# Reordering of the attention prologue: PSUM bank assignment, split K and V projections, input load split and Pool setup order

A Trainium2 kernel in raw Bass, reviewed for correctness before it was run.

## The reference

~~~python
import numpy as np
import jax
import jax.numpy as jnp
def _softmax(x, axis=-1):
    return jax.nn.softmax(x, axis=axis)
def _gelu(x):
    return jax.nn.gelu(x, approximate=True)
def _silu(x):
    return jax.nn.silu(x)
def _sigmoid(x):
    return jax.nn.sigmoid(x)
def _layernorm(x, axis=-1, eps=1e-05):
    m = jnp.mean(x, axis=axis, keepdims=True)
    v = jnp.var(x, axis=axis, keepdims=True)
    return (x - m) / jnp.sqrt(v + eps)
def _scatter_add(tgt, idx, src, axis=0):
    return tgt.at[idx].add(src)
def _segment_sum(src, seg, n):
    return jax.ops.segment_sum(src, seg, n)
kernel_name = 'mk_xattn_ffn_d1_seqx_r8_c1fb85'
def setup_inputs(seed: int=0):
    np.random.seed(seed)
    _w = jnp.asarray
    def _rec_inputs():
        import jax
        import jax.numpy as jnp
        _rk = jax.random.key(seed)
        x = 7.22e-05 + 1 * jax.random.normal(jax.random.fold_in(_rk, 1), (32, 64, 128), jnp.float32)
        _lenS = 64 - jax.random.randint(jax.random.fold_in(_rk, 7), (32,), 0, max(1, 64 // 4) + 1, jnp.int32)
        _lenS2 = 64 - jax.random.randint(jax.random.fold_in(_rk, 8), (32,), 0, max(1, 64 // 4) + 1, jnp.int32)
        _ctx_768P = jax.random.normal(jax.random.fold_in(_rk, 11), (32, 16, 96), jnp.float32)
        _ctx_768c = jax.random.dirichlet(jax.random.fold_in(_rk, 511), 0.3 * jnp.ones((16,), jnp.float32), (32, 64))
        _ctx_768t = jnp.einsum('bsk,bkd->bsd', _ctx_768c, _ctx_768P)
        _ctx_768t = _ctx_768t * jax.lax.rsqrt(jnp.mean(jnp.square(_ctx_768t)) + 1e-12) * 0.953939
        ctx_768 = -0.000191848 + 0.999787 * (_ctx_768t + 0.3 * jax.random.normal(jax.random.fold_in(_rk, 611), (32, 64, 96), jnp.float32))
        return (x, ctx_768)
    x, ctx_768 = _rec_inputs()
    def _L0_xattn_setup():
        import jax, jax.numpy as jnp
        import numpy as np
        Q_DIM = 128
        KV_DIM = 96
        HEADS = 16
        DK = Q_DIM // HEADS
        key = jax.random.key(seed)
        ks = jax.random.split(key, 6)
        B, T_q, T_kv = (4, 256, 256)
        s_q = 1.0 / np.sqrt(Q_DIM)
        s_kv = 1.0 / np.sqrt(KV_DIM)
        return {'q_tokens': jax.random.normal(ks[0], (B, T_q, Q_DIM), jnp.float32), 'kv_tokens': jax.random.normal(ks[1], (B, T_kv, KV_DIM), jnp.float32), 'Wq': jax.random.normal(ks[2], (Q_DIM, Q_DIM), jnp.float32) * s_q, 'Wk': jax.random.normal(ks[3], (Q_DIM, KV_DIM), jnp.float32) * s_kv, 'Wv': jax.random.normal(ks[4], (Q_DIM, KV_DIM), jnp.float32) * s_kv, 'Wo': jax.random.normal(ks[5], (Q_DIM, Q_DIM), jnp.float32) * s_q}
    _L0_xattn_all = _L0_xattn_setup()
    _L0_xattn_in = {k: v for k, v in _L0_xattn_all.items() if k in ('Wq', 'Wk', 'Wv', 'Wo')}
    del _L0_xattn_all
    def _L0_ffn_setup():
        import jax, jax.numpy as jnp
        import numpy as np
        B, S, D, E, F = (2, 256, 128, 8, 512)
        key = jax.random.key(seed)
        ks = jax.random.split(key, 4)
        return {'hidden_states': jax.random.normal(ks[0], (B, S, D), dtype=jnp.float32), 'Wr': jax.random.normal(ks[1], (D, E), dtype=jnp.float32) * (1.0 / np.sqrt(D)), 'W1': jax.random.normal(ks[2], (E, D, F), dtype=jnp.float32) * (1.0 / np.sqrt(D)), 'b1': jnp.zeros((E, F), dtype=jnp.float32), 'W2': jax.random.normal(ks[3], (E, F, D), dtype=jnp.float32) * (1.0 / np.sqrt(F)), 'b2': jnp.zeros((E, D), dtype=jnp.float32)}
    _L0_ffn_all = _L0_ffn_setup()
    _L0_ffn_in = {k: v for k, v in _L0_ffn_all.items() if k in ('Wr', 'W1', 'b1', 'W2', 'b2')}
    del _L0_ffn_all
    return {'x': x, 'ctx_768': ctx_768, 'L0_xattn_Wq': _L0_xattn_in['Wq'], 'L0_xattn_Wk': _L0_xattn_in['Wk'], 'L0_xattn_Wv': _L0_xattn_in['Wv'], 'L0_xattn_Wo': _L0_xattn_in['Wo'], 'L0_ffn_Wr': _L0_ffn_in['Wr'], 'L0_ffn_W1': _L0_ffn_in['W1'], 'L0_ffn_b1': _L0_ffn_in['b1'], 'L0_ffn_W2': _L0_ffn_in['W2'], 'L0_ffn_b2': _L0_ffn_in['b2']}
def reference(x, ctx_768, L0_xattn_Wq, L0_xattn_Wk, L0_xattn_Wv, L0_xattn_Wo, L0_ffn_Wr, L0_ffn_W1, L0_ffn_b1, L0_ffn_W2, L0_ffn_b2):
    import jax
    import jax.numpy as jnp
    def _L0_xattn_ref(q_tokens, kv_tokens, Wq, Wk, Wv, Wo):
        import jax, jax.numpy as jnp
        import numpy as np
        Q_DIM = 128
        KV_DIM = 96
        HEADS = 16
        DK = Q_DIM // HEADS
        B, T_q, _ = q_tokens.shape
        T_kv = kv_tokens.shape[1]
        q = q_tokens @ Wq.T
        k = kv_tokens @ Wk.T
        v = kv_tokens @ Wv.T
        q = q.reshape(B, T_q, HEADS, DK).transpose(0, 2, 1, 3)
        k = k.reshape(B, T_kv, HEADS, DK).transpose(0, 2, 1, 3)
        v = v.reshape(B, T_kv, HEADS, DK).transpose(0, 2, 1, 3)
        scale = 1.0 / jnp.sqrt(jnp.asarray(DK, q.dtype))
        attn = jnp.einsum('bhqd,bhkd->bhqk', q, k) * scale
        attn = jax.nn.softmax(attn, axis=-1)
        out = jnp.einsum('bhqk,bhkd->bhqd', attn, v)
        out = out.transpose(0, 2, 1, 3).reshape(B, T_q, Q_DIM)
        return out @ Wo.T
    def _L0_ffn_ref(hidden_states, Wr, W1, b1, W2, b2):
        import jax, jax.numpy as jnp
        import numpy as np
        B, S, D, E, F = (2, 256, 128, 8, 512)
        b, s, d = hidden_states.shape
        e = Wr.shape[1]
        x = hidden_states.reshape(b * s, d)
        router_logits = x @ Wr
        router_probs = jax.nn.softmax(router_logits, axis=-1)
        expert_idx = jnp.argmax(router_probs, axis=-1)
        p_max = jnp.max(router_probs, axis=-1, keepdims=True)
        def expert_mlp(w1, bb1, w2, bb2):
            h = jax.nn.gelu(x @ w1 + bb1, approximate=False)
            return h @ w2 + bb2
        outs = jax.vmap(expert_mlp)(W1, b1, W2, b2)
        onehot = jax.nn.one_hot(expert_idx, e, dtype=x.dtype)
        next_states = jnp.einsum('te,etd->td', onehot, outs)
        out = p_max * next_states
        return out.reshape(b, s, d)
    x = x + _L0_xattn_ref(_layernorm(x, axis=-1), ctx_768, L0_xattn_Wq, L0_xattn_Wk, L0_xattn_Wv, L0_xattn_Wo)
    x = x + _L0_ffn_ref(_layernorm(x, axis=-1), L0_ffn_Wr, L0_ffn_W1, L0_ffn_b1, L0_ffn_W2, L0_ffn_b2)
    return x
_drawn_inputs = setup_inputs
def setup_inputs(seed=0):
    import zlib
    import numpy as np
    out = dict(_drawn_inputs(seed))
    spreads = {'L0_ffn_b1': (0.0, 0.355), 'L0_ffn_b2': (0.0, 0.1)}
    factors = {}
    for name, (base, spread) in spreads.items():
        noise = np.random.default_rng([zlib.crc32(name.encode()), seed]).standard_normal(out[name].shape)
        drawn = base * np.exp(spread * noise) if base else spread * noise
        out[name] = jnp.asarray(drawn.astype(out[name].dtype))
    for name, factor in factors.items():
        out[name] = (out[name] * factor).astype(out[name].dtype)
    return out
~~~

## The kernel before

This version passed the check below.

Parts that the change does not touch are left out, as marked.

~~~python
import numpy as np
from contextlib import ExitStack
import concourse.bass as bass
from concourse import mybir
from concourse.alu_op_type import AluOpType as ALU
B, S, D = 32, 64, 128
KV = 96
H = 16
DK = D // H
E, F = 8, 512
P = 128
TOK = B * S
TILES = TOK // P
GROUPS = 4
GB = B // GROUPS
GT = TILES // GROUPS
GC = TOK // GROUPS
HP = H // 2
C = HP // 2
VC = 2 * DK + 2
FC = F // P
RW = D + 4
MEAN, VAR, RSTD, TOP = D, D + 1, D + 2, D + 3
SLOTS = TILES
CODES = E * SLOTS
JOBS = TILES + E - 1
JC = JOBS + 1
EARLY = TILES - 4
BY_ACT = 10
EPS = 1e-5
KV_PARTS = {"wk": D, "wv": D, "ctx_t": TOK}
CONST_PARTS = {"ident": P, "wq": D, "wo": D, "wr": E, "parity": 2, "own_pair": 2, "first": E, "token1": TILES, "count_up": P, "earlier": E, "tile_of": 1}
CONST16_PARTS = {"tri": P, "position": P, "code_row": CODES}
NOWHERE = 4095
def build(nc, a):
    f32, f16, i32, u32 = mybir.dt.float32, mybir.dt.float16, mybir.dt.int32, mybir.dt.uint32
    ACT, AX = mybir.ActivationFunctionType, mybir.AxisListType
    ds = bass.ds
    ctx = ExitStack()
    with ctx:
        def sb(name, shape, dt=f32):
            return ctx.enter_context(nc.sbuf_tensor(name, shape, dt))
        def sem(name):
            return ctx.enter_context(nc.semaphore(name))
# ... lines 45 to 106 left out
        distance = k_diag[:, 1, 0:BY_ACT * P].rearrange("p (t n) -> p t n", n=P)
        where_code = k_diag[:, 0, TILES * P // 2:TILES * P].bitcast(f16).rearrange("p (t n) -> p t n", n=CODES)
        cnt_i = sb("cnt_i", [P, 2, E], i32)
        ends = sb("ends", [P, E])
# ... lines 111 to 113 left out
        NG = 6
        FIRST = 5
        TURNS = (JOBS - FIRST - 2) // NG
        JW = -(-(NG + 3) // 4) * 4
# ... lines 118 to 127 left out
        OWN = 3
        gathered = sb("gathered", [P, JOBS, RW])
        xf = sb("xf", [P, 2, D])
        xf_t = sb("xf_t", [D, 2, P])
        hid_t = k_diag[:, 2, 0:2 * F].rearrange("p (k n) -> p k n", k=2)
        yb = sb("yb", [P, 2, D])
        res = sb("res", [P, NG, D])
        bank = [ctx.enter_context(nc.psum_tensor(f"bank{i}", [P, 512], f32)) for i in range(8)]
        x_mid = nc.dram_tensor("x_mid", [TOK, RW], f32, kind="Internal").ap()
        const16_in, const_in, ffn_in = sem("const16_in"), sem("const_in"), sem("ffn_in")
        ctx_in = [sem("ctx_in0"), sem("ctx_in1")]
        x_in = [sem("x_in0"), sem("x_in1")]
        still_set, zero_set, filled = sem("still_set"), sem("zero_set"), sem("filled")
        zeroed = [sem("zeroed0"), sem("zeroed1"), sem("zeroed2")]
        v_fixed, k0_placed = sem("v_fixed"), sem("k0_placed")
        stats_done, moments_done, rstd1_in, rstd1_done, xn_done = (
            sem("stats_done"), sem("moments_done"), sem("rstd1_in"), sem("rstd1_done"), sem("xn_done"))
        k_done, v_done, xt_done, q_done = sem("k_done"), sem("v_done"), sem("xt_done"), sem("q_done")
        k_out, v_out0, v_out1, xt_out, q_out = (
            sem("k_out"), sem("v_out0"), sem("v_out1"), sem("xt_out"), sem("q_out"))
        k_diag_in = [sem("k_diag_in0"), sem("k_diag_in1")]
        v_now_done = sem("v_now_done")
# ... lines 150 to 195 left out
                    do_job(q, n)
            at_start(0, FIRST + TURNS * NG)
            for n in range(FIRST + TURNS * NG, JOBS):
                do_job(0, n)
        def got_of(n):
            return got[n if n < OWN else OWN + (n - OWN) % NG]
        def gathers_by(q, n):
            return 1 if n < OWN else q + (n - OWN) // NG + 1
        def experts_of(engine, q, n):
            turn, m0 = (0, 0) if n == 0 else ((n - FIRST) // NG + 1, n - 2)
            _, e = nc.values_load_multi_w_load_instructions(
                job_i[0:1, ds((q + turn) * JW, NG + 3)], engines=[engine], min_val=0, max_val=E - 1,
                skip_runtime_bounds_check_because="they are counts, so not negative, and the minimum with E - 1 is taken")
            return {m0 + i: e[i] for i in range(NG + 3)}
        def at(i, n):
            return isinstance(i, int) and i == n
        LAG_XM, LAG_X2T, LAG_ROUTE, LAG_ROW = 3, 4, 5, 6
        PEEL, ATT_END = LAG_ROW, TILES + LAG_ROW
        KV_BANKS = ((0, 3), (1, 4), (2, 5), (7, 6))
        XT_BANKS = (0, 7, 5, 7)
        Q_BANKS = (1, 7, 5, 5)
        def place_v(g, m, half, par):
            n = g * GB + m
            dst = v_diag[half * S:(half + 1) * S, n:n + GB - 1:2, :, par, half * DK:(half + 1) * DK]
            src = bank[KV_BANKS[g][1]][m * S:(m + 1) * S, :].rearrange("p (t c m h d) -> p t c m h d", t=GT, m=2, h=2, d=DK)[:, :, :, half, par, :]
            return dst, src
        def keep_clock(n):
            for _ in range(n):
                nc.tensor.matmul(bank[6][:, :], still[:, 0:P], still[:, :], start=True, stop=True)
        block = ctx.enter_context(nc.Block())
        @block.sync
        def _(sp):
            xr = a["x"].rearrange("p (t d) -> p t d", d=D)
            sp.dma_start(kv_in[:, 0:2 * D + GC], a["kv_in"][:, 0:2 * D + GC]).then_inc(ctx_in[0], 16)
            sp.dma_start(consts[:, :], a["consts"]).then_inc(const_in, 16)
            sp.dma_start(rows[:, 0:2 * GT, 0:D], xr[:, 0:2 * GT, :]).then_inc(x_in[0], 16)
            sp.dma_start(kv_in[:, 2 * D + GC:], a["kv_in"][:, 2 * D + GC:]).then_inc(ctx_in[1], 16)
            sp.dma_start(rows[:, 2 * GT:, 0:D], xr[:, 2 * GT:, :]).then_inc(x_in[1], 16)
            def place_k(g0, g1, s):
                for hp in range(HP):
                    r = slice(hp * 2 * DK, (hp + 1) * 2 * DK)
                    c = slice(g0 * GC, g1 * GC)
                    sp.dma_start(k_diag[r, hp, c], k_t[r, c]).then_inc(s, 16)
            sp.wait_ge(k_out, 1)
            sp.wait_ge(zeroed[1], 1)
            place_k(1, 2, k_diag_in[0])
            sp.dma_start(consts16[:, :], a["consts16"]).then_inc(const16_in, 16)
            sp.wait_ge(k_out, GROUPS - 1)
            sp.wait_ge(zeroed[2], HP)
            place_k(2, GROUPS, k_diag_in[1])
            sp.dma_start(b2[:, :], a["b2"].partition_broadcast(P)).then_inc(ffn_in, 16)
            sp.dma_start(w1[:, :], a["w1"]).then_inc(ffn_in, 16)
            sp.dma_start(w2[:, :], a["w2"]).then_inc(ffn_in, 16)
            mid = x_mid.rearrange("(t p) w -> p t w", p=P)
            with sp.Fori(0, TILES) as t:
                sp.wait_ge(row_kept, t + 1)
                sp.wait_ge(row_done, t + 1)
                sp.dma_start(mid[:, ds(t, 1), :], rows[:, ds(t, 1), :]).then_inc(rows_out, 16)
        @block.tensor
        def _(pe):
            mm = nc.tensor.matmul
            def project_kv(g):
                k_bank, v_bank = KV_BANKS[g]
                mm(bank[k_bank][:, :], wk[:, :], ctx_t[:, g * GC:(g + 1) * GC], start=True, stop=True).then_inc(k_done, 1)
                for i in range(GT):
                    t = g * GT + i
                    last = mm(bank[v_bank][:, i * D:(i + 1) * D], ctx_t[:, t * P:(t + 1) * P], wv[:, :], start=True, stop=True)
                last.then_inc(v_done, 1)
            def transpose_xn(g):
                b = XT_BANKS[g]
                pe.wait_ge(xn_done, (g + 1) * GT)
                for i in range(GT):
                    last = nc.tensor.transpose(bank[b][:, i * P:(i + 1) * P], xn[:, g * GT + i, :], ident[:, :])
                last.then_inc(xt_done, 1)
            def project_q(g):
                pe.wait_ge(xt_out, g + 1)
                mm(bank[Q_BANKS[g]][:, :], wq[:, :], q_t[:, g * GC:(g + 1) * GC], start=True, stop=True).then_inc(q_done, 1)
            def v_moved(groups):
                pe.wait_ge(v_out0, 4 * groups)
                pe.wait_ge(v_out1, 4 * groups)
            pe.wait_ge(still_set, 1)
            keep_clock(8)
            pe.wait_ge(ctx_in[0], 16)
            project_kv(0)
            pe.wait_ge(ctx_in[1], 16)
            project_kv(1)
            pe.wait_ge(const_in, 16)
            pe.wait_ge(k0_placed, 6)
            transpose_xn(0)
            project_kv(2)
            pe.wait_ge(k_out, 1)
            project_q(0)
            project_kv(3)
            def project_later(p, half):
                if at(p, 0) and half == 1:
                    pe.wait_ge(k_out, GROUPS - 1)
                    transpose_xn(1)
                if at(p, 1) and half == 0:
                    project_q(1)
                if at(p, 1) and half == 1:
                    v_moved(3)
                    transpose_xn(2)
                if at(p, 2) and half == 0:
                    project_q(2)
                    pe.wait_ge(q_out, 2)
                    transpose_xn(3)
                    v_moved(GROUPS)
                if at(p, 2) and half == 1:
                    pe.wait_ge(xt_out, 4)
                if at(p, 3) and half == 0:
                    pe.wait_ge(q_out, 3)
                    project_q(3)
                if at(p, 4) and half == 0:
                    pe.wait_ge(q_out, 4)
            def half_step(p, j):
                b = 2 * p + j
                if valid(b, B):
                    pe.wait_ge(q_par_done, b + 1)
                    mm(bank[j][:, :], q_par[:, j, :, :], k_diag[:, :, ds(b * S, S)], start=True, stop=True).then_inc(s_done, 1)
                if at(p, 0) and j == 1:
                    pe.wait_ge(k_out, 2)
                if at(p, 1) and j == 0:
                    v_moved(2)
                if valid(b - 1, B):
                    pe.wait_ge(sub_done, b)
                    for c in range(C):
                        last = nc.tensor.transpose(bank[3 - j][:, c * P:(c + 1) * P], s_sub[:, 1 - j, c * P:(c + 1) * P], ident[:, :])
                    last.then_inc(st_done, 1)
                if valid(b - 2, B):
                    pe.wait_ge(exp_done, b - 1)
                    if j == 0:
                        after(pe, o_done, p - 1)
                    else:
                        pe.wait_ge(v_now_done, p)
                    for c in range(C):
                        for m in range(2):
                            n = 2 * c + m
                            last = mm(bank[4][j * S:(j + 1) * S, n * VC:(n + 1) * VC], p_t[:, j, n * S:(n + 1) * S],
                                      v_now[:, c, m, :] if j else v_diag[:, ds(b - 2, 1), c, m, :], start=True, stop=True)
                    last.then_inc(pv_done, 1)
            def iteration(p):
                if at(p, GT):
                    pe.wait_ge(k_diag_in[0], HP * 16)
                if at(p, PEEL - 1):
# ... lines 340 to 348 left out
                if valid(p - LAG_ROUTE, TILES):
                    pe.wait_ge(x2t_out, p - LAG_ROUTE + 1)
                    if not valid(p - 3, TILES):
                        pe.wait_ge(logit_done, p - LAG_ROUTE)
                    mm(bank[7][:, P:P + E], xn2_t[:, :], wr[:, :], start=True, stop=True).then_inc(route_done, 1)
                if valid(p - LAG_X2T, TILES):
                    pe.wait_ge(xn2_done, p - LAG_X2T + 1)
# ... lines 356 to 358 left out
                if valid(p - 2, TILES):
                    pe.wait_ge(ot_out, p - 1)
                    after(pe, logit_done, p - LAG_ROUTE + 1)
                    mm(bank[7][:, 0:D], o_t[:, :], wo[:, :], start=True, stop=True).then_inc(proj_done, 1)
                if at(p, TILES):
                    count(0, EARLY)
            def count(t0, t1):
                pe.wait_ge(onehot_done, 1 if t0 == 0 else 2)
                out = bank[0][:, 0:(TILES + 1) * E].rearrange("p (t e) -> p t e", e=E)
                last_t = TILES - 1
                mm(out[:, t0:t1, :], tri[:, :], onehot[:, t0:t1, :], start=t0 == 0, stop=False, skip_group_check=True)
                for t in range(t0, t1):
                    n = TILES - t
                    last = mm(out[:, t + 1:TILES + 1, :], ones[:, :], onehot[:, t:t + 1, :].to_broadcast([P, n, E]),
                              start=False, stop=t == last_t, skip_group_check=True)
                last.then_inc(rank_done, 1)
            def mark(t0, t1):
                pe.wait_ge(code_placed, t1)
                pe.wait_ge(pos_placed, t1)
                for t in range(t0, t1):
                    last = mm(bank[1][0:CODES, 0:P], where_code[:, t, :], where_pos[:, t, :], start=t == 0, stop=t == TILES - 1)
                if t1 == TILES:
                    last.then_inc(table_done, 1)
            pipeline(pe, iteration, PEEL, TILES, ATT_END)
            count(EARLY, TILES)
# ... lines 384 to 386 left out
            pe.wait_ge(pick_done, 1)
            mm(bank[2][:, 0:JC], table[:, :], pick[:, :], start=True, stop=True).then_inc(slots_done, 1)
            keep_clock(11)
            pe.wait_ge(ffn_in, 3 * 16)
# ... lines 391 to 395 left out
            def up(q, n):
# ... lines 397 to 399 left out
                for c in range(FC):
                    last = mm(bank[k][:, c * P:(c + 1) * P], w1_now[:, k, c * P:(c + 1) * P], xf_t[:, k, :], start=True, stop=True)
                last.then_inc(h_done, 1)
            def down(q, n):
                j, k = q * NG + n, n % 2
# ... lines 405 to 407 left out
                for c in range(FC):
                    last = mm(bank[4 + k][:, 0:D], hid_t[:, k, c * P:(c + 1) * P], w2[:, ds(e * (FC * D) + c * D, D)],
                              start=c == 0, stop=c == FC - 1)
                last.then_inc(y_done, 1)
            expert = {}
            def load_experts(q, n):
# ... lines 414 to 417 left out
                    transpose_x(q, n + 1)
                if has_job(q, n - 1):
                    down(q, n - 1)
            transpose_x(0, 0)
            load_experts(0, 0)
            all_jobs(pe, do_job, load_experts)
            down(0, JOBS - 1)
        @block.scalar
        def _(act):
            go = nc.scalar.activation
            act.wait_ge(zero_set, 1)
            go(k_diag[:, :, 0:GC], zero[:, 0:1].unsqueeze(2).to_broadcast([P, HP, GC]), ACT.Copy).then_inc(zeroed[0], 1)
            act.wait_ge(k_done, 1)
            act.wait_ge(const_in, 16)
            act.wait_ge(zeroed[0], 1)
            for quarter in range(2):
                r = slice(quarter * 32, (quarter + 1) * 32)
                for m in range(2):
                    go(k_diag[r, 2 * quarter + m, 0:GC], bank[KV_BANKS[0][0]][r, :], ACT.Copy, scale=own_pair[r, m:m + 1]).then_inc(k0_placed, 1)
            def move_k(g):
                act.wait_ge(k_done, g + 1)
                go(k_t[:, g * GC:(g + 1) * GC], bank[KV_BANKS[g][0]][:, :], ACT.Copy).then_inc(k_out, 1)
            def move_v(g):
                act.wait_ge(v_done, g + 1)
                act.wait_ge(v_fixed, 1)
                for half in range(2):
                    for par in range(2):
                        go(*place_v(g, 1, half, par), ACT.Copy).then_inc(v_out1, 1)
            def move_xt(g):
                act.wait_ge(xt_done, g + 1)
                go(q_t[:, g * GC:(g + 1) * GC], bank[XT_BANKS[g]][:, :], ACT.Copy).then_inc(xt_out, 1)
            def move_q(g):
                act.wait_ge(q_done, g + 1)
                go(q_t[:, g * GC:(g + 1) * GC], bank[Q_BANKS[g]][:, :], ACT.Copy).then_inc(q_out, 1)
            move_k(1)
            move_xt(0)
            move_v(0)
            move_k(2)
            move_q(0)
            move_k(3)
            move_v(1)
            def exps(b, j):
                act.wait_ge(st_done, b + 1)
                go(p_t[:, j, :], bank[2 + j][:, :], ACT.Exp, scale=float(DK) ** -0.5).then_inc(exp_done, 1)
            def iteration(p):
                if valid(2 * p - 1, B):
# ... lines 464 to 471 left out
                if valid(p - 2, TILES):
                    act.wait_ge(ot_done, p - 1)
                    go(o_t[:, :], bank[6][:, 0:P], ACT.Copy).then_inc(ot_out, 1)
                if valid(2 * p, B):
                    exps(2 * p, 0)
# ... lines 477 to 482 left out
                if valid(p - LAG_X2T, TILES):
                    act.wait_ge(x2t_done, p - LAG_X2T + 1)
                    go(xn2_t[:, :], bank[5][:, 0:P], ACT.Copy).then_inc(x2t_out, 1)
                if valid(p - LAG_XM, TILES):
                    t = p - LAG_XM
                    act.wait_ge(nshift_done, t + 1)
                    go(xn2[:, :], row[:, 0:D], ACT.Identity, scale=row[:, RSTD:TOP], bias=nshift[:, :]).then_inc(xn2_done, 1)
                    go(rows[:, ds(t, 1), 0:TOP].rearrange("p a d -> p (a d)"), row[:, 0:TOP], ACT.Copy).then_inc(row_kept, 1)
                if valid(p - LAG_ROUTE, TILES):
                    t = p - LAG_ROUTE
                    after(act, gsum_done, t)
                    act.wait_ge(logit_done, t + 1)
                    go(gexp[:, :], logit[:, ds(t, 1), :].rearrange("p a e -> p (a e)"), ACT.Exp,
                       accum_out=gsum[:, ds(t, 1)]).then_inc(gsum_done, 1)
                if at(p, TILES + 1):
# ... lines 498 to 500 left out
            def distances(t0, t1):
                act.wait_ge(located, 1)
                for t in range(t0, t1):
                    go(distance[:, t, :], position[:, :], ACT.Square, bias=neg_pos[:, t:t + 1]).then_inc(distance_done, 1)
            def place_positions():
                act.wait_ge(distance_done, BY_ACT)
                go(where_pos[:, 0:BY_ACT, :], distance[:, :, :], ACT.Relu, scale=-1.0, bias=one[:, :]).then_inc(pos_placed, BY_ACT)
            pipeline(act, iteration, PEEL, TILES, ATT_END)
            place_positions()
            def move_x(q, n):
                j, k = q * NG + n, n % 2
                act.wait_ge(xft_done, j + 1)
                after(act, h_done, j - 1)
                go(xf_t[:, k, :], bank[6 + k][:, 0:P], ACT.Copy).then_inc(xft_out, 1)
            def gelu(q, n):
                j, k = q * NG + n, n % 2
                act.wait_ge(h_done, j + 1)
                after(act, y_done, j - 1)
                for c in range(FC):
                    last = go(hid_t[:, k, c * P:(c + 1) * P], bank[k][:, c * P:(c + 1) * P], ACT.Gelu, bias=w1_now[:, k, F + c:F + c + 1])
                last.then_inc(gelu_done, 1)
            def do_job(q, n):
                if has_job(q, n + 1):
                    move_x(q, n + 1)
                gelu(q, n)
            act.wait_ge(table_done, 1)
            go(table[:, :], bank[1][0:CODES, 0:P], ACT.Copy).then_inc(table_out, 1)
            go(scratch[:, :], one[:, :], ACT.Gelu)
            move_x(0, 0)
            all_jobs(act, do_job, lambda q, n: None)
        @block.vector
        def _(dve):
            v = nc.vector
            v.memset(k_diag[:, :, GC:2 * GC], 0.0).then_inc(zeroed[1], 1)
            def measure(g):
                dve.wait_ge(x_in[g // 2], 16)
                tiles = range(g * GT, (g + 1) * GT)
                for t in tiles:
                    v.bn_stats(stats[:, t, :], rows[:, t, 0:D]).then_inc(stats_done, 1)
                dve.wait_ge(stats_done, (g + 1) * GT)
                for t in tiles:
                    v.bn_aggr(moments[:, t, :], stats[:, t, :]).then_inc(moments_done, 1)
            def normalise(g):
                dve.wait_ge(rstd1_done, g + 1)
                for t in range(g * GT, (g + 1) * GT):
                    v.tensor_scalar(xn[:, t, :], rows[:, t, 0:D], moments[:, t, 0:1], rstd1[:, t:t + 1],
                                    ALU.subtract, ALU.mult).then_inc(xn_done, 1)
            def move_v(g):
                dve.wait_ge(v_done, g + 1)
                dve.wait_ge(v_fixed, 1)
                for half in range(2):
                    for par in range(2):
                        v.tensor_copy(*place_v(g, 0, half, par)).then_inc(v_out0, 1)
            measure(0)
            dve.wait_ge(k_done, 1)
            dve.wait_ge(const_in, 16)
            dve.wait_ge(zeroed[0], 1)
            for quarter in range(2, 4):
                r = slice(quarter * 32, (quarter + 1) * 32)
                v.tensor_tensor(k_diag[r, 2 * quarter:2 * quarter + 2, 0:GC], bank[KV_BANKS[0][0]][r, :].unsqueeze(1).to_broadcast([32, 2, GC]),
                                own_pair[r, :].unsqueeze(2).to_broadcast([32, 2, GC]), ALU.mult).then_inc(k0_placed, 1)
            normalise(0)
            measure(1)
            move_v(0)
            normalise(1)
            move_v(1)
            measure(2)
            weighted = bank[4][:, 0:2 * C * VC].rearrange("p (n w) -> p n w", w=VC)
            def largest(b, j):
                dve.wait_ge(s_done, b + 1)
                v.reduce_max(s_max[:, j, :], bank[j][:, :].rearrange("p (h k) -> p h k", h=HP), AX.X).then_inc(max_done, 1)
            def shift(b, j):
                dve.wait_ge(max_done, b + 1)
                v.tensor_tensor(s_sub[:, j, :].rearrange("p (h k) -> p h k", h=HP), bank[j][:, :].rearrange("p (h k) -> p h k", h=HP),
                                s_max[:, j, :].unsqueeze(2).to_broadcast([P, HP, S]), ALU.subtract).then_inc(sub_done, 1)
            def iteration(p):
                o, m, r, w = p - 2, p - LAG_XM, p - LAG_ROUTE, p - LAG_ROW
                if valid(o, TILES):
                    dve.wait_ge(pv_done, 2 * (o + 1))
                    v.reciprocal(den[:, :, :], weighted[:, :, 2 * DK:VC]).then_inc(den_done, 1)
                if valid(m, TILES):
                    dve.wait_ge(proj_done, m + 1)
                    after(dve, row_kept, m)
                    v.tensor_tensor(row[:, 0:D], bank[7][:, 0:D], rows[:, ds(m, 1), 0:D].rearrange("p a d -> p (a d)"), ALU.add).then_inc(xm_done, 1)
                if valid(o, TILES):
                    dve.wait_ge(den_done, o + 1)
                    v.tensor_tensor(o_sb[:, :].rearrange("p (n m d) -> p n m d", n=2 * C, m=2),
                                    weighted[:, :, 0:2 * DK].rearrange("p n (m d) -> p n m d", m=2),
                                    den[:, :, :].unsqueeze(3).to_broadcast([P, 2 * C, 2, DK]), ALU.mult).then_inc(o_done, 1)
                if valid(2 * p, B):
                    largest(2 * p, 0)
# ... lines 592 to 596 left out
                if valid(m, TILES):
                    dve.wait_ge(stats2_done, m + 1)
                    dve.sem_inc(dve_met, 1)
                    v.bn_aggr(row[:, MEAN:VAR + 1], stats2[:, :]).then_inc(moments2_done, 1)
                if valid(w, TILES):
                    dve.wait_ge(gsum_done, w + 1)
                    v.reciprocal(rows[:, ds(w, 1), TOP:RW].rearrange("p a d -> p (a d)"), gsum[:, ds(w, 1)]).then_inc(row_done, 1)
                if valid(r, TILES):
                    dve.wait_ge(route_done, r + 1)
# ... lines 606 to 636 left out
            def choose(t0, t1):
# ... lines 638 to 642 left out
                t = slice(t0, t1)
                then(v.scalar_tensor_tensor(cand[:, t, :], logit[:, t, :], 0.0, first[:, :].unsqueeze(1).to_broadcast([P, n, E]),
                                            ALU.is_ge, ALU.mult))
                then(v.reduce_max(best[:, t], cand[:, t, :], AX.X))
                v.tensor_tensor(onehot[:, t, :], cand[:, t, :], best[:, t].unsqueeze(2).to_broadcast([P, n, E]), ALU.is_equal).then_inc(onehot_done, 1)
            def locate():
                t = slice(0, EARLY)
# ... lines 650 to 657 left out
            def place(t0, t1):
                for t in range(t0, t1):
                    last = v.tensor_scalar(where_code[:, t, :], code_row[:, :], code[:, t:t + 1], token1[:, t:t + 1], ALU.is_equal, ALU.mult)
                last.then_inc(code_placed, t1 - t0)
            def place_positions(t0, t1):
                for t in range(t0, t1):
                    last = v.tensor_scalar(where_pos[:, t, :], position[:, :], neg_pos[:, t:t + 1], 0.0, ALU.add, ALU.is_equal)
                last.then_inc(pos_placed, t1 - t0)
            pipeline(dve, iteration, PEEL, TILES, ATT_END)
            place(10, EARLY)
# ... lines 668 to 686 left out
            then(v.tensor_tensor_scan(ends[:, :], tiles_of, tiles_of, 0.0, ALU.add, ALU.bypass))
            then(v.tensor_tensor(past[:, :, :], jobs.unsqueeze(2).to_broadcast([P, JC, E]),
                                 ends[:, :].unsqueeze(1).to_broadcast([P, JC, E]), ALU.is_ge))
            dve.wait_ge(slots_done, 1)
            v.tensor_scalar(from_row[:, :], bank[2][:, 0:JC], -1.0, 0.0, ALU.add, ALU.max).then_inc(from_done, 1)
            then(v.reduce_sum(job[:, :], past[:, :, :], AX.X))
            for turn in range(TURNS + 2):
                j0 = 0 if turn == 0 else FIRST - 2 + (turn - 1) * NG
                last = v.tensor_single_scalar(job_i[:, turn * JW:turn * JW + NG + 3], job[:, j0:j0 + NG + 3], float(E - 1), ALU.min)
            then(last)
            dve.sem_inc(jobs_done, 1)
            then(v.tensor_scalar(empty[:, :], bank[2][:, 0:JC], 0.0, float(NOWHERE + 1), ALU.is_equal, ALU.mult))
            v.scalar_tensor_tensor(to_row[:, :], empty[:, :], -1.0, bank[2][:, 0:JC], ALU.add, ALU.add).then_inc(to_done, 1)
# ... lines 700 to 733 left out
            for n in range(2):
                norm_x(0, n)
            all_jobs(dve, do_job, load_experts)
            finish(0, JOBS - 2)
            finish(0, JOBS - 1)
        @block.gpsimd
        def _(pool):
            g_ = nc.gpsimd
            n_filled = [0]
            def alone(ins):
                n_filled[0] += 1
                ins.then_inc(filled, 1)
                pool.wait_ge(filled, n_filled[0])
            g_.memset(still[:, :], 0.0).then_inc(still_set, 1)
            g_.memset(zero[:, :], 0.0).then_inc(zero_set, 1)
            alone(g_.memset(one[:, :], 1.0))
            alone(g_.memset(neg_half[:, :], -0.5))
            alone(g_.memset(eps[:, :], EPS))
            for h in range(2):
                r = slice(h * S, (h + 1) * S)
                alone(g_.memset(v_diag[r, :, :, :, (1 - h) * DK:(2 - h) * DK].rearrange("p b c m d -> p (b c m) d"), 0.0))
                alone(g_.memset(v_diag[r, :, :, :, 2 * DK:VC], 0.0))
                alone(g_.memset(v_diag[r, :, :, :, 2 * DK + h:2 * DK + h + 1], 1.0))
            alone(g_.memset(ones[:, :], 1.0))
            pool.sem_inc(v_fixed, 1)
            def invert(g):
                t = slice(g * GT, (g + 1) * GT)
                pool.wait_ge(moments_done, (g + 1) * GT)
                g_.tensor_tensor(rstd1[:, t], moments[:, t, 1], eps[:, t], ALU.add).then_inc(rstd1_in, 1)
                pool.wait_ge(rstd1_in, g + 1)
                g_.tensor_tensor(rstd1[:, t], rstd1[:, t], neg_half[:, t], ALU.pow).then_inc(rstd1_done, 1)
            def zero_k(hp):
                g_.memset(k_diag[:, hp, 2 * GC:GROUPS * GC], 0.0).then_inc(zeroed[2], 1)
            invert(0)
            zero_k(0)
            invert(1)
            pool.wait_ge(const_in, 16)
            pool.wait_ge(q_out, 1)
            def spread_q(b, j):
                after(pool, s_done, b - 1)
                pool.sem_inc(pool_met, 1)
                g_.tensor_tensor(q_par[:, j, :, :], q_t[:, ds(b * S, S)].unsqueeze(1).to_broadcast([P, 2, S]),
                                 parity[:, :].unsqueeze(2).to_broadcast([P, 2, S]), ALU.mult).then_inc(q_par_done, 1)
            def iteration(p):
                if valid(2 * p + 1, B):
                    spread_q(2 * p + 1, 1)
                if at(p, 1) or at(p, 2) or at(p, 3):
                    zero_k(2 * p)
                if at(p, 1):
                    pool.wait_ge(v_out1, 4)
                if at(p, GT + 1):
                    pool.wait_ge(v_out1, 4 * GROUPS)
                    pool.wait_ge(q_out, GROUPS)
                if valid(2 * p - 1, B):
                    after(pool, pv_done, 2 * p - 2)
                    pool.sem_inc(pool_met, 1)
                    g_.tensor_copy(v_now[:, :, :, :], v_diag[:, ds(2 * p - 1, 1), :, :, :].rearrange("p a c m w -> p (a c) m w")).then_inc(v_now_done, 1)
                if at(p, GT - 1):
                    pool.wait_ge(q_out, 2)
                if valid(2 * p + 2, B):
                    spread_q(2 * p + 2, 0)
# ... lines 795 to 798 left out
                if valid(p - LAG_XM, TILES):
                    t = p - LAG_XM
                    pool.wait_ge(moments2_done, t + 1)
                    g_.tensor_tensor(vare[:, :], row[:, VAR:RSTD], eps[:, 0:1], ALU.add).then_inc(vare_done, 1)
                    pool.wait_ge(vare_done, t + 1)
                    g_.tensor_tensor(row[:, RSTD:TOP], vare[:, :], neg_half[:, 0:1], ALU.pow).then_inc(rstd2_done, 1)
                    pool.wait_ge(rstd2_done, t + 1)
                    pool.sem_inc(pool_met, 1)
                    g_.tensor_scalar(nshift[:, :], row[:, MEAN:VAR], row[:, RSTD:TOP], -1.0, ALU.mult, ALU.mult).then_inc(nshift_done, 1)
            spread_q(0, 0)
            pipeline(pool, iteration, PEEL, TILES - 2, TILES + LAG_XM)
            pool.wait_ge(rows_out, TILES * 16)
            def gather(j):
                if j >= OWN + NG:
                    pool.wait_ge(xf_done, j - NG + 1)
                pool.sem_inc(pool_met, 1)
                g_.indirect_dma_start(out=gathered[:, j, :], out_offset=None, in_=x_mid,
                                      in_offset=bass.IndirectOffsetOnAxis(ap=from_row[:, j:j + 1].bitcast(u32), axis=0)).then_inc(got_of(j), 16)
            def scatter(j):
                pool.wait_ge(res_done, j + 1)
                pool.sem_inc(pool_met, 1)
                g_.indirect_dma_start(out=a["out"], out_offset=bass.IndirectOffsetOnAxis(ap=to_row[:, j:j + 1].bitcast(u32), axis=0),
                                      in_=res[:, j % NG, :], in_offset=None, bounds_check=TOK - 1, oob_is_err=False).then_inc(put[j % NG], 16)
            pool.wait_ge(from_done, 1)
            for j in range(OWN + NG):
                gather(j)
            pool.wait_ge(to_done, 1)
            for j in range(JOBS):
                scatter(j)
                if OWN + NG + j < JOBS:
                    gather(OWN + NG + j)
            for r in range(NG):
                pool.wait_ge(put[r], len(range(r, JOBS, NG)) * 16)
    return nc
_INS = ["x", "kv_in", "consts", "consts16", "w1", "w2", "b2"]
def kernel(x, ctx_768, L0_xattn_Wq, L0_xattn_Wk, L0_xattn_Wv, L0_xattn_Wo,
# ... lines 835 to 838 left out
    data = {
        "x": c(np.asarray(x).reshape(TILES, P, D).transpose(1, 0, 2)).reshape(P, TILES * D),
        "ctx_t": c(np.asarray(ctx_768).reshape(TOK, KV).T),
        "wq": c(np.asarray(L0_xattn_Wq).T), "wk": c(np.asarray(L0_xattn_Wk).T),
        "wv": c(np.asarray(L0_xattn_Wv).T),
        "wo": c(np.asarray(L0_xattn_Wo).T.reshape(C, 2, 2, DK, D).transpose(0, 2, 1, 3, 4)).reshape(D, D),
        "wr": c(np.asarray(L0_ffn_Wr)),
        "w1": c(np.concatenate([np.asarray(L0_ffn_W1).transpose(1, 0, 2),
# ... lines 847 to 849 left out
        "ident": np.eye(P, dtype=np.float32),
        "parity": c(((np.arange(P)[:, None] // DK) % 2 == np.arange(2)[None, :]).astype(np.float32)),
        "own_pair": c(((np.arange(P)[:, None] // (2 * DK)) % 2 == np.arange(2)[None, :]).astype(np.float32)),
        "tri": np.triu(np.ones((P, P), np.float16), 1),
        "first": np.broadcast_to((E - np.arange(E)).astype(np.float32), (P, E)).copy(),
        "token1": (np.arange(P)[:, None] + P * np.arange(TILES)[None, :] + 1).astype(np.float32),
# ... lines 856 to 865 left out
    for name in _INS:
        arrays[f"in_{name}"] = data[name]
        aps[name] = nc.dram_tensor(f"in_{name}", data[name].shape, mybir.dt.from_np(data[name].dtype), kind="ExternalInput").ap()
    aps["out"] = nc.dram_tensor("out_x", [TOK, D], mybir.dt.float32, kind="ExternalOutput").ap()
# ... lines 870 to 873 left out
~~~

## The change

The change shortens the time before the first attention scores. The first group of x gets its own small DMA issued ahead of the constants, and Pool inverts the first group's variances before it finishes preparing `v_diag`. K and V projections become separate functions, and the first normalised group is now transposed into bank 6, so TensorE need not first wait for K group 0 to leave bank 0. The last V projection moves behind the first two score matmuls, where TensorE would otherwise wait.

~~~diff
--- before.py
+++ after.py
@@ -210,15 +210,15 @@
         def at(i, n):
             return isinstance(i, int) and i == n
         LAG_XM, LAG_X2T, LAG_ROUTE, LAG_ROW = 3, 4, 5, 6
         PEEL, ATT_END = LAG_ROW, TILES + LAG_ROW
-        KV_BANKS = ((0, 3), (1, 4), (2, 5), (7, 6))
-        XT_BANKS = (0, 7, 5, 7)
+        K_BANKS, V_BANKS = (0, 1, 2, 7), (3, 4, 5, 6)
+        XT_BANKS = (6, 7, 5, 7)
         Q_BANKS = (1, 7, 5, 5)
         def place_v(g, m, half, par):
             n = g * GB + m
             dst = v_diag[half * S:(half + 1) * S, n:n + GB - 1:2, :, par, half * DK:(half + 1) * DK]
-            src = bank[KV_BANKS[g][1]][m * S:(m + 1) * S, :].rearrange("p (t c m h d) -> p t c m h d", t=GT, m=2, h=2, d=DK)[:, :, :, half, par, :]
+            src = bank[V_BANKS[g]][m * S:(m + 1) * S, :].rearrange("p (t c m h d) -> p t c m h d", t=GT, m=2, h=2, d=DK)[:, :, :, half, par, :]
             return dst, src
         def keep_clock(n):
             for _ in range(n):
                 nc.tensor.matmul(bank[6][:, :], still[:, 0:P], still[:, :], start=True, stop=True)
@@ -226,12 +226,12 @@
         @block.sync
         def _(sp):
             xr = a["x"].rearrange("p (t d) -> p t d", d=D)
             sp.dma_start(kv_in[:, 0:2 * D + GC], a["kv_in"][:, 0:2 * D + GC]).then_inc(ctx_in[0], 16)
+            sp.dma_start(rows[:, 0:GT, 0:D], xr[:, 0:GT, :]).then_inc(x_in[0], 16)
             sp.dma_start(consts[:, :], a["consts"]).then_inc(const_in, 16)
-            sp.dma_start(rows[:, 0:2 * GT, 0:D], xr[:, 0:2 * GT, :]).then_inc(x_in[0], 16)
             sp.dma_start(kv_in[:, 2 * D + GC:], a["kv_in"][:, 2 * D + GC:]).then_inc(ctx_in[1], 16)
-            sp.dma_start(rows[:, 2 * GT:, 0:D], xr[:, 2 * GT:, :]).then_inc(x_in[1], 16)
+            sp.dma_start(rows[:, GT:, 0:D], xr[:, GT:, :]).then_inc(x_in[1], 16)
             def place_k(g0, g1, s):
                 for hp in range(HP):
                     r = slice(hp * 2 * DK, (hp + 1) * 2 * DK)
                     c = slice(g0 * GC, g1 * GC)
@@ -253,14 +253,14 @@
                 sp.dma_start(mid[:, ds(t, 1), :], rows[:, ds(t, 1), :]).then_inc(rows_out, 16)
         @block.tensor
         def _(pe):
             mm = nc.tensor.matmul
-            def project_kv(g):
-                k_bank, v_bank = KV_BANKS[g]
-                mm(bank[k_bank][:, :], wk[:, :], ctx_t[:, g * GC:(g + 1) * GC], start=True, stop=True).then_inc(k_done, 1)
+            def project_k(g):
+                mm(bank[K_BANKS[g]][:, :], wk[:, :], ctx_t[:, g * GC:(g + 1) * GC], start=True, stop=True).then_inc(k_done, 1)
+            def project_v(g):
                 for i in range(GT):
                     t = g * GT + i
-                    last = mm(bank[v_bank][:, i * D:(i + 1) * D], ctx_t[:, t * P:(t + 1) * P], wv[:, :], start=True, stop=True)
+                    last = mm(bank[V_BANKS[g]][:, i * D:(i + 1) * D], ctx_t[:, t * P:(t + 1) * P], wv[:, :], start=True, stop=True)
                 last.then_inc(v_done, 1)
             def transpose_xn(g):
                 b = XT_BANKS[g]
                 pe.wait_ge(xn_done, (g + 1) * GT)
@@ -275,18 +275,22 @@
                 pe.wait_ge(v_out1, 4 * groups)
             pe.wait_ge(still_set, 1)
             keep_clock(8)
             pe.wait_ge(ctx_in[0], 16)
-            project_kv(0)
+            project_k(0)
+            project_v(0)
             pe.wait_ge(ctx_in[1], 16)
-            project_kv(1)
+            project_k(1)
+            project_v(1)
             pe.wait_ge(const_in, 16)
-            pe.wait_ge(k0_placed, 6)
             transpose_xn(0)
-            project_kv(2)
+            project_k(2)
             pe.wait_ge(k_out, 1)
             project_q(0)
-            project_kv(3)
+            project_v(2)
+            project_k(3)
+            pe.wait_ge(k0_placed, 6)
+            pe.wait_ge(q_out, 1)
             def project_later(p, half):
                 if at(p, 0) and half == 1:
                     pe.wait_ge(k_out, GROUPS - 1)
                     transpose_xn(1)
@@ -312,8 +316,9 @@
                 if valid(b, B):
                     pe.wait_ge(q_par_done, b + 1)
                     mm(bank[j][:, :], q_par[:, j, :, :], k_diag[:, :, ds(b * S, S)], start=True, stop=True).then_inc(s_done, 1)
                 if at(p, 0) and j == 1:
+                    project_v(3)
                     pe.wait_ge(k_out, 2)
                 if at(p, 1) and j == 0:
                     v_moved(2)
                 if valid(b - 1, B):
@@ -432,12 +437,12 @@
             act.wait_ge(zeroed[0], 1)
             for quarter in range(2):
                 r = slice(quarter * 32, (quarter + 1) * 32)
                 for m in range(2):
-                    go(k_diag[r, 2 * quarter + m, 0:GC], bank[KV_BANKS[0][0]][r, :], ACT.Copy, scale=own_pair[r, m:m + 1]).then_inc(k0_placed, 1)
+                    go(k_diag[r, 2 * quarter + m, 0:GC], bank[K_BANKS[0]][r, :], ACT.Copy, scale=own_pair[r, m:m + 1]).then_inc(k0_placed, 1)
             def move_k(g):
                 act.wait_ge(k_done, g + 1)
-                go(k_t[:, g * GC:(g + 1) * GC], bank[KV_BANKS[g][0]][:, :], ACT.Copy).then_inc(k_out, 1)
+                go(k_t[:, g * GC:(g + 1) * GC], bank[K_BANKS[g]][:, :], ACT.Copy).then_inc(k_out, 1)
             def move_v(g):
                 act.wait_ge(v_done, g + 1)
                 act.wait_ge(v_fixed, 1)
                 for half in range(2):
@@ -532,9 +537,9 @@
         def _(dve):
             v = nc.vector
             v.memset(k_diag[:, :, GC:2 * GC], 0.0).then_inc(zeroed[1], 1)
             def measure(g):
-                dve.wait_ge(x_in[g // 2], 16)
+                dve.wait_ge(x_in[min(g, 1)], 16)
                 tiles = range(g * GT, (g + 1) * GT)
                 for t in tiles:
                     v.bn_stats(stats[:, t, :], rows[:, t, 0:D]).then_inc(stats_done, 1)
                 dve.wait_ge(stats_done, (g + 1) * GT)
@@ -554,13 +559,15 @@
             measure(0)
             dve.wait_ge(k_done, 1)
             dve.wait_ge(const_in, 16)
             dve.wait_ge(zeroed[0], 1)
-            for quarter in range(2, 4):
+            def place_k0(quarter):
                 r = slice(quarter * 32, (quarter + 1) * 32)
-                v.tensor_tensor(k_diag[r, 2 * quarter:2 * quarter + 2, 0:GC], bank[KV_BANKS[0][0]][r, :].unsqueeze(1).to_broadcast([32, 2, GC]),
+                v.tensor_tensor(k_diag[r, 2 * quarter:2 * quarter + 2, 0:GC], bank[K_BANKS[0]][r, :].unsqueeze(1).to_broadcast([32, 2, GC]),
                                 own_pair[r, :].unsqueeze(2).to_broadcast([32, 2, GC]), ALU.mult).then_inc(k0_placed, 1)
+            place_k0(2)
             normalise(0)
+            place_k0(3)
             measure(1)
             move_v(0)
             normalise(1)
             move_v(1)
@@ -748,24 +755,27 @@
             g_.memset(zero[:, :], 0.0).then_inc(zero_set, 1)
             alone(g_.memset(one[:, :], 1.0))
             alone(g_.memset(neg_half[:, :], -0.5))
             alone(g_.memset(eps[:, :], EPS))
-            for h in range(2):
+            def prepare_v(h):
                 r = slice(h * S, (h + 1) * S)
                 alone(g_.memset(v_diag[r, :, :, :, (1 - h) * DK:(2 - h) * DK].rearrange("p b c m d -> p (b c m) d"), 0.0))
                 alone(g_.memset(v_diag[r, :, :, :, 2 * DK:VC], 0.0))
                 alone(g_.memset(v_diag[r, :, :, :, 2 * DK + h:2 * DK + h + 1], 1.0))
-            alone(g_.memset(ones[:, :], 1.0))
-            pool.sem_inc(v_fixed, 1)
             def invert(g):
                 t = slice(g * GT, (g + 1) * GT)
                 pool.wait_ge(moments_done, (g + 1) * GT)
                 g_.tensor_tensor(rstd1[:, t], moments[:, t, 1], eps[:, t], ALU.add).then_inc(rstd1_in, 1)
                 pool.wait_ge(rstd1_in, g + 1)
                 g_.tensor_tensor(rstd1[:, t], rstd1[:, t], neg_half[:, t], ALU.pow).then_inc(rstd1_done, 1)
             def zero_k(hp):
                 g_.memset(k_diag[:, hp, 2 * GC:GROUPS * GC], 0.0).then_inc(zeroed[2], 1)
+            prepare_v(0)
             invert(0)
+            pool.wait_ge(rstd1_done, 1)
+            prepare_v(1)
+            alone(g_.memset(ones[:, :], 1.0))
+            pool.sem_inc(v_fixed, 1)
             zero_k(0)
             invert(1)
             pool.wait_ge(const_in, 16)
             pool.wait_ge(q_out, 1)
~~~

## The check

The check is the build for the chip, then a run in the instruction-level simulator with its race detector on. The run must end, and the outputs must be finite and agree with the reference within bounds. The ways it can end:

A. it passes
B. a data race: two accesses to the same memory (SBUF, PSUM or DRAM) that nothing orders, a PSUM bank conflict among them
C. a semaphore race: a wait that different increments can meet, or an increment or clear that is not ordered with a wait and can change what the wait sees
D. deadlock or hang: instructions wait on each other for ever, whether the build finds the cycle, the simulator stops, or the run times out
E. NaN or inf turns up in an output or on the way
F. wrong values: finite, but they differ from the reference by more than the check allows
G. a read of memory that was never written or still holds another tile's data, or an access out of bounds
H. the build refuses the kernel: no space, an operand or instruction that the hardware rules do not allow, or a check of the builder such as low-precision accumulation
I. the chip stops the program with an error

## The review, before the run

**Bank 6 carries the most new traffic.** Its uses in order are `keep_clock(8)`, `transpose_xn(0)` (now `XT_BANKS[0] = 6`), ACT's `move_xt(0)`, then `project_v(3)`.
- The first two are both on TensorE, in program order.
- ACT reads after `xt_done >= 1`.
- `project_v(3)` comes after `project_q(0)`, which executed `pe.wait_ge(xt_out, g + 1)` with g = 0, so the read has finished.
- V group 3 must then survive until `v_moved(GROUPS)` at p = 2. In the old version it sat in bank 6 from the prologue to that same wait, so no other user can fall in the interval.

**Other banks.**
- Bank 0: K0 is read by ACT on partitions 0-63 and DVE on 64-127, which are different quadrants. The next write is the first score matmul, after `pe.wait_ge(k0_placed, 6)`. Nothing between the old and new place of that wait touches bank 0 or reads `k_diag`.
- Bank 1: K1, then Q0 after `k_out >= 1`, then scores of b = 1 after the new `q_out >= 1`.
- Bank 2: K2, then score transposes in `half_step(0, 1)` after `k_out >= 2`.
- Banks 3 and 4: V0 and V1, reused at p = 1 after `v_moved(2)`.
- Bank 5: V2, reused by `transpose_xn(2)` after `v_moved(3)`.
- Bank 7: K3, reused by `transpose_xn(1)` after `k_out >= 3`.

**Counts.** `k_done` still rises in the order K0, K1, K2, K3 and `v_done` in the order V0 to V3, both from TensorE alone. `k0_placed` gets four increments from ACT and two from DVE, and the wait is for all six. `at(p, 0) and j == 1` holds once, in a peeled trip, so V3 is projected exactly once. `filled` keeps its running count across the split `prepare_v`, because `n_filled` is shared.

**Deadlock through the late V3.** Before `project_v(3)`, TensorE needs:
- `xn_done >= 4` and two `k0_placed` from DVE's prologue;
- `xt_out`, `k_out`, `q_out` and four `k0_placed` from ACT's prologue;
- `q_par_done >= 2` from Pool.

Of TensorE, ACT's prologue asks only for K0-K3, V0, V1, the first transpose and Q0. All of these are issued before the loop; K3 precedes the new waits. Pool's second spread has a trivial `after(pool, s_done, 0)`. No wait for `v_done >= 4` inside the loop can therefore block the path to V3. V3 also precedes the `sub_done` wait in that half step.

**Deadlock through the later `v_fixed`.** Pool needs `moments_done >= 4`, from DVE's `measure(0)`, before `invert(0)`. It then finishes `prepare_v(1)` and raises `v_fixed`. DVE reaches `move_v(0)` only after `measure(1)`, so Pool's `invert(1)` has its eight moments. `normalise(0)` between the two `place_k0` calls needs `rstd1_done >= 1`, which depends only on `measure(0)`. No cycle.

**Loads.** `rows[:, 0:GT]` signals `x_in[0]` and `rows[:, GT:]` signals `x_in[1]`. `x_in[min(g, 1)]` selects 0, 1, 1, 1, matching the split at tile 4. DVE waits for both before the residual add, and later writers of `rows` follow DVE.

**Initialisation.** `eps` and `neg_half` are complete before `invert(0)`. Both halves of `v_diag` and `ones` are complete before `v_fixed`. `ctx_t`, `wk` and `wv` are covered by the two `ctx_in` waits; `wq` and `ident` by `const_in`.

**Numerics and rules.** The shapes of the compute instructions and the arithmetic are unchanged. Each projection and transpose is a complete group, so clearing accumulation bits loses no open sum.

**Least trusted place.** It is `project_v(3)` after the first scores. `s_done >= 1` no longer implies that the last read of `ctx_t` has finished. This would matter only if an unshown buffer such as `s_sub` shared `kv_in`; the aliases shown use `k_diag`. A leftover use of the removed names `KV_BANKS` or `project_kv` in unshown lines would stop the build, but every K and V move goes through the edited helpers.

A 90%, B 4%, C 1%, D 2%, E 0.5%, F 1%, G 0.5%, H 0.9%, I 0.1%.

Forecast: A.

## The result

The version passed the check.

## Which parts matter

Each of these was run through the same check:

- the change without its part at lines 757 to 768 (from `alone(g_.memset(ones[:, :], 1.0))`) of the kernel before: read memory that it had not written, or went out of bounds ("RuntimeError: Attempt to read data for sbuf tensor v_diag (id: 22) accessed memory that's partially uninitialized")

## Why

The change reorders work within TensorE, DVE, Pool and the sync queue, and each moved piece keeps an ordering edge that can be quoted.

**`v_diag` preparation on Pool.** `place_v` fills columns `half * DK:(half + 1) * DK` of each partition half. The memsets in `prepare_v` fill the other value columns and the columns `2 * DK:VC`, so the two sets are disjoint. Readers need both. `alone` waits on `filled` after each memset, and `pool.sem_inc(v_fixed, 1)` follows the last one. Both `move_v` helpers wait on `v_fixed`. TensorE waits on their increments in `v_moved(2)` before its first product with `v_diag`.

One run tests this area. With the part from `alone(g_.memset(ones[:, :], 1.0))` left out, the run failed with "sbuf tensor v_diag (id: 22) accessed memory that's partially uninitialized". The likely reading is that `for h in range(2):` had still become `def prepare_v(h):` while the calls were missing. Only the columns from `place_v` were then written, which fits "partially". The run shows that the calls are needed. It does not show which instruction read first, nor that the position of the `v_fixed` increment matters.

**Bank 6.** `transpose_xn(0)` now writes it, ACT reads it in `move_xt(0)`, and `project_v(3)` writes it later. `project_q(0)` runs `pe.wait_ge(xt_out, g + 1)` before that, on the same engine, so the read has finished. Issuing `project_v(3)` between `transpose_xn(0)` and `project_q(0)` would let it overwrite the bank under ACT's read (not run).

**Bank 0.** `pe.wait_ge(k0_placed, 6)` used to stand before `transpose_xn(0)` because that transpose overwrote bank 0. Moving the wait is safe because `XT_BANKS[0]` moved too. The six increments are four from ACT and two from `place_k0(2)` and `place_k0(3)`, and all come before the first score matmul. Keeping bank 0 for the transpose with the wait moved would race with the K0 copies (not run).

**Bank 1.** Q0 overwrites K1 after `pe.wait_ge(k_out, 1)`. The scores of b = 1 need ACT's read of Q0 to be over. The added `pe.wait_ge(q_out, 1)` says so, but Pool already waits for `q_out` before any `spread_q`, and TensorE waits for `q_par_done`. The added wait looks redundant for this bank.

**Late V3.** In code order, ACT's and DVE's prologues need only `v_done` up to 2. `project_v(2)` and `project_k(3)` are issued before the loop. `project_v(3)` stands at p = 0, j = 1, before `v_moved(3)` at p = 1 and `v_moved(GROUPS)` at p = 2. Placing it behind `v_moved(GROUPS)` would leave TensorE waiting for V3 copies whose source it had not yet produced (not run).

**Pool and DVE.** `measure(0)` precedes `place_k0(2)` and `normalise(0)`, so Pool's `invert(0)` gets its four moments. `measure(1)` precedes `move_v(0)`, the first DVE wait on `v_fixed`. No cycle closes.

**Load split.** The first x DMA covers `0:GT` and the second `GT:`. `x_in[min(g, 1)]` gives 0, 1, 1, 1. The old `g // 2` would let `measure(1)` read tiles 4 to 7 on the first DMA's signal (not run).

The evidence does not test the other parts separately. It does not show whether the prologue became shorter. Lines left out above, such as the callers of `project_later`, are covered only by the passing run.

## On a chip

No chip run is shown, so neither the speed that the reordering aims at nor the chip's result is established. ACT and DVE read bank 0 on partitions 0-63 and 64-127 with nothing ordering them; the Trainium skill's page "PSUM — Partial Sum Buffer" reports different quadrants of one bank as clean when measured, so this pairing should carry over.

## The review in hindsight

The forecast was right. The deciding step was following bank 6 through its users and closing it with `pe.wait_ge(xt_out, g + 1)` inside `project_q(0)`, together with listing what TensorE must receive before `project_v(3)`.

Two points are right but could say more. The review says the scores of b = 1 come "after the new `q_out >= 1`", which holds. Pool's `pool.wait_ge(q_out, 1)` before `spread_q(0, 0)`, followed by `q_par_done`, already supplied that order.

"Both halves of `v_diag` and `ones` are complete before `v_fixed`" is correct but stops short of the readers. The memset columns are disjoint from those of `place_v`, so the edge that matters runs from `v_fixed` through `v_out0` and `v_out1` to `v_moved` on TensorE, and through `v_out1` to Pool's own waits before it copies from `v_diag` into `v_now`. The one leave-out run failed on this buffer.

The concern about `ctx_t` being read later was a fair one to raise, and the pass shows no failure from it.

## What to carry to other kernels

When straight-line setup becomes a function so that it can be moved, confirm that every call is present and that the done-signal follows the last one. The run with that part left out ended in a read of partly unwritten `v_diag`. List the columns each writer fills, since the part of a buffer that a reader takes is ready only when every engine that writes into that part is done. The Trainium skill's page "PSUM — Partial Sum Buffer" warns that an increment on a trailing nop, a sequencer instruction, is not a completion signal, so check that a bare `sem_inc` comes after a wait or an explicit drain that covers the work it announces.
